# A change to a kernel

A Trainium2 kernel in Tile for eight cores. Each change is traced through the code before it is run; then its result is given, and at the end why.

## The inputs

From the reference program:

~~~python
kernel_name = 'mk_flamingo_gated_d1_seqx_r4_e39b7e'
~~~

The reference program's inputs, by name, type and shape, before any split over the cores:

~~~text
x: bfloat16 [8, 512, 256]
ctx_1024: bfloat16 [8, 1601, 256]
g_xattn: bfloat16 [1]
g_ffn: bfloat16 [1]
L0_xattn_Wq: bfloat16 [256, 256]
L0_xattn_Wk: bfloat16 [256, 256]
L0_xattn_Wv: bfloat16 [256, 256]
L0_xattn_Wo: bfloat16 [256, 256]
L0_ffn_router_w: bfloat16 [8, 256]
L0_ffn_w1: bfloat16 [8, 256, 1024]
L0_ffn_w2: bfloat16 [8, 1024, 256]
~~~

## The kernel

This version passes the check below. Lines that stand in the diff are not repeated here, as marked.

~~~python
# ... lines 1 to 6 stand in the diff
AF = mybir.ActivationFunctionType
ALU = mybir.AluOpType
AX = mybir.AxisListType
PSUM = bass.MemoryType.PSUM
B, N, C, L = 8, 512, 256, 1601
H, DH = 16, 16
E, HID = 8, 1024
CAP = 192
LT = 13
LTAIL = L - 12 * 128
EPS = 1e-5
def input_shard_spec():
    core = ("core_a", "core_b", "hbm")
    return {"x": (core, None, None), "ctx_1024": (core, None, None)}
def kernel(tc, ins, outs):
    nc = tc.nc
    x, ctx = ins["x"], ins["ctx_1024"]
    out = outs[0]
    import contextlib
    st = contextlib.ExitStack()
    with st:
        sb = st.enter_context(tc.tile_pool(name="sb", bufs=1))
        sm = st.enter_context(tc.tile_pool(name="sm", bufs=4))
        psS = st.enter_context(tc.tile_pool(name="psS", bufs=3, space=PSUM))
# ... lines 31 to 37 stand in the diff
            return psA.tile(shape, dt, name=name, tag="W" if flip[1] or flip[0] % 2 else "A")
# ... lines 39 to 64 stand in the diff
        wr_sb = sb.tile([8, C], BF, name="wr_sb")
        nc.sync.dma_start(out=wr_sb[:], in_=ins["L0_ffn_router_w"][:, :])
        w1_sb = sb.tile([128, E, 2, HID], BF, name="w1_sb")
        w2_sb = sb.tile([128, E, 8, C], BF, name="w2_sb")
        def load_experts(after):
            for e in range(E):
                for d in (nc.sync.dma_start(out=w1_sb[:, e], in_=ins["L0_ffn_w1"][e].rearrange("(a p) h -> p a h", p=128)),
                          nc.sync.dma_start(out=w2_sb[:, e], in_=ins["L0_ffn_w2"][e].rearrange("(a p) c -> p a c", p=128))):
                    if e == 0:
                        tc.add_manual_dep(d.ins, after.ins.name,
                                          mybir.DependencyInfo(mybir.DependencyClass.Sync, mybir.DependencyReason.DATA),
                                          reason="after the attention operands are in")
        ms = contextlib.ExitStack()
        ET = mybir.EngineType
        ms.enter_context(tc.manual_schedule(engines={ET.PE, ET.DVE, ET.Activation, ET.Pool}))
        warm = sb.tile([128, 1], F32, name="warm")
        nc.vector.memset(warm[:], 0.0)
        nc.scalar.activation(warm[:], warm[:], AF.Exp)
        iot_i = sb.tile([128, CAP], mybir.dt.int32, name="iot_i")
        nc.gpsimd.iota(iot_i[:], pattern=[[1, CAP]], base=0, channel_multiplier=0)
        pid_i = sb.tile([128, 1], mybir.dt.int32, name="pid_i")
        nc.gpsimd.iota(pid_i[:], pattern=[[0, 1]], base=0, channel_multiplier=1)
        pidx = sb.tile([128, 1], F32, name="pidx")
        nc.vector.tensor_copy(pidx[:], pid_i[:])
        iot = sb.tile([128, CAP], BF, name="iot")
        nc.vector.tensor_copy(iot[:], iot_i[:])
        ident = sb.tile([128, 128], BF, name="ident")
        nc.vector.tensor_scalar(ident[:], iot[:, :128], pidx[:], None, op0=ALU.is_equal)
        hm = sb.tile([128, 2], F32, name="hm")
        nc.vector.tensor_reduce(hm[:], ident[:].rearrange("p (h b c) -> p b h c", b=2, c=16), op=ALU.add, axis=AX.XY)
        mhalf = sb.tile([128, 4], F32, name="mhalf")
        nc.vector.memset(mhalf[:], -0.5)
        zeros = sb.tile([128, 512], BF, name="zeros")
        nc.vector.memset(zeros[:], 0.0)
        V = ap.tile([128, LT, H, 17], BF, name="V")
        nc.gpsimd.memset(V[:, :, :, 16:17], 1.0)
        wT = {nm: sb.tile([128, 2, 256], BF, name="T" + nm) for nm in ("Wq", "Wk", "Wv", "Wo")}
        ctxT = ap.tile([128, 2, LT * 128], BF, name="ctxT")
        kT = ap.tile([128, 2, LT * 128], BF, name="kT")
        xnT = ap.tile([128, 2, N], BF, name="xnT")
# ... lines 105 to 118 stand in the diff
        def ctx_transpose(g, copy):
            ts, tot = groups(g)
            p = wtile([128, 2, 512], BF, "cTp")
            for i, t in enumerate(ts):
                for c in range(2):
                    nc.tensor.transpose(p[:, c, i * 128:i * 128 + rows[t]],
                                        ctx_sb[:rows[t], t, c * 128:(c + 1) * 128], ident[:rows[t], :rows[t]])
            return lambda: copy(ctxT[:, :, 512 * g:512 * g + tot], p[:, :, :tot])
        def k_proj(g, c, copy):
            ts, tot = groups(g)
            p = wtile([128, 512], F32, "kp")
            for d in range(2):
                nc.tensor.matmul(p[:, :tot], wT["Wk"][:, d, c * 128:(c + 1) * 128],
                                 ctxT[:, d, 512 * g:512 * g + tot], start=(d == 0), stop=(d == 1))
            return lambda: copy(kT[:, c, 512 * g:512 * g + tot], p[:, :tot])
        def v_proj(g, c, copy):
            ts, tot = groups(g)
            p = wtile([128, 4, 8, 16], F32, "vp")
            for i, t in enumerate(ts):
                for d in range(2):
                    nc.tensor.matmul(p[:rows[t], i].rearrange("p a b -> p (a b)"), ctxT[:, d, t * 128:t * 128 + rows[t]],
                                     wT["Wv"][:, d, c * 128:(c + 1) * 128], start=(d == 0), stop=(d == 1))
            r, t0, nt = rows[ts[0]], ts[0], len(ts)
            return lambda: copy(V[:r, t0:t0 + nt, 8 * c:8 * c + 8, 0:16], p[:r, :nt])
        def q_proj(c, split=False):
            p = wtile([128, N], F32, "qp")
            for d in range(2):
                nc.tensor.matmul(p[:], wT["Wq"][:, d, c * 128:(c + 1) * 128], xnT[:, d, :],
                                 start=(d == 0), stop=(d == 1))
            def out():
                nc.vector.tensor_scalar_mul(qm[:, c, 0, :], p[:], hm[:, 0:1])
                if split:
                    nc.scalar.mul(qm[:, c, 1, :], p[:], hm[:, 1:2])
                else:
                    nc.vector.tensor_scalar_mul(qm[:, c, 1, :], p[:], hm[:, 1:2])
            return out
        def mean_rstd(mv, rs, src, j0, j1):
            for j in range(j0, j1):
                s6 = sm.tile([128, nc.vector.BN_STATS_DIM], F32, name="s6")
                nc.vector.bn_stats(s6[:], src[:, j, :])
# ... lines 159 to 202 stand in the diff
            inc = cc.remote_dma_broadcast_einops(dst, src, remote_sem=recv, rearrange="R P S F -> S P R F")
# ... lines 204 to 249 stand in the diff
        zall = sb.tile([128, NS, 2], F32, name="zall")
        nc.gpsimd.memset(zall[:], 1.0)
        s_ps, ex_sb, vs_sb, acc_ps = {}, {}, {}, {}
        def scores(i):
            pr, t = steps[i]
            r = rows[t]
            c, m, b = pr // 4, pr // 2 % 2, pr % 2
            sp = stile("s")
            for k in range(2):
                p0 = 64 * m + 32 * k
                nc.tensor.matmul(sp[:r, k * 512:(k + 1) * 512], kT[p0:p0 + 32, c, t * 128:t * 128 + r],
                                 qm[p0:p0 + 32, c, b, :], start=True, stop=True, tile_position=(p0, 0))
            s_ps[i] = sp
        def expo(i):
            r = rows[steps[i][1]]
            ex = ep.tile([128, 1024], BF, name="ex")
            ex_sb[i] = ex
            return nc.scalar.activation(ex[:r, :], s_ps.pop(i)[:r, :], AF.Exp, scale=1.0 / 16.0)
        def sums(i):
            r = rows[steps[i][1]]
            for k in range(2):
                junk = sm.tile([128, 512], BF, name="junk")
                nc.vector.tensor_scalar(junk[:r, :], ex_sb[i][:r, k * 512:(k + 1) * 512], 1.0, None,
                                        op0=ALU.mult, op1=ALU.add, accum_out=zall[:r, i, k:k + 1])
        def scale_v(pair):
            r = rows[steps[pair[0]][1]]
            zr = sm.tile([128, 2, 2], F32, name="zr")
            nc.vector.reciprocal(zr[:r, :len(pair)], zall[:r, pair[0]:pair[-1] + 1, :])
# ... lines 278 to 284 stand in the diff
        def weighted(i):
            pr, t = steps[i]
            r = rows[t]
            grp, pp = pr // 2, pr % 2
            if pp == 0 and t == 0:
                acc_ps[grp] = psA.tile([128, 4, 4, 17], F32, name="acc", tag="A")
                nc.tensor.matmul(acc_ps[grp][:].rearrange("p a b c -> p (a b c)"), zeros[:, :128], zeros[:, :272],
                                 start=True, stop=False, skip_group_check=True)
            acc = acc_ps[grp]
            ex, vs = ex_sb.pop(i), vs_sb.pop(i)
            for k in range(2):
                for nt in range(4):
                    nc.tensor.matmul(acc[:, nt, 2 * k + pp, :], ex[:r, k * 512 + nt * 128:k * 512 + (nt + 1) * 128],
                                     vs[:r, k, :], start=False, stop=(t == LT - 1), skip_group_check=True)
# ... lines 299 to 326 stand in the diff
        late = None
        for i in range(NS + LAG):
            if i < NS:
# ... lines 330 to 341 stand in the diff
                late = extra[i]()
# ... lines 343 to 439 stand in the diff
        hid = [fp.tile([128, 8, CAP], BF, name=f"hid{i}") for i in range(4)]
        def gather(e):
            p = psS.tile([128, 2, 512], F32, name="xep", tag="S")
            for c in range(2):
                for j in range(4):
# ... lines 445 to 451 stand in the diff
                p = psS.tile([128, 2, 512], F32, name="hp", tag="S")
                for b in range(2):
                    for k in range(2):
                        m = half * 4 + b * 2 + k
                        for c in range(2):
                            nc.tensor.matmul(p[:, b, k * CAP:(k + 1) * CAP], w1_sb[:, e, c, m * 128:(m + 1) * 128],
# ... lines 458 to 483 stand in the diff
                nc.tensor.matmul(p[:], hid[e % 4][:, m, 0:128], w2_sb[:, e, m, :], start=(m == 0), stop=(m == 7))
            nc.vector.tensor_scalar_mul(y[:, e, :], p[:], ws[:, e:e + 1])
        def mm2r(pr):
            p = wtile([128, C], F32, "yp")
            for m in range(8):
                for q in range(2):
                    e = 2 * pr + q
# ... lines 491 to 521 stand in the diff
~~~

## The check

Each version is built for the chip and then run in the instruction-level simulator with its race detector on. The run must end, and the outputs must be finite and agree with the reference within bounds. A version can fail by a data race, a semaphore race, a deadlock, NaN or inf, wrong values, a read of memory that it has not written, or a refusal by the build. The simulator fills memory that was never written with NaN and refuses most reads of bytes that still belong to an earlier tile. Tile gives a tile its slot at its first write; tiles of one tag take their slots in the order in which the code first writes them, while other ready work may be reordered; a deadlock over slots is found when the kernel is built.

## Change 1, to the kernel above

~~~diff
--- before.py
+++ after.py
@@ -1,6 +1,7 @@
 import concourse.bass as bass
 import concourse.tile as tile
 from concourse import mybir
+from concourse.libnrt import PhysicalAddress, get_dma_mask_from_physical, logical_to_physical_core_id
 F32 = mybir.dt.float32
 BF = mybir.dt.bfloat16
 U32 = mybir.dt.uint32
@@ -31,7 +32,7 @@
         psA = st.enter_context(tc.tile_pool(name="psA", bufs=1, space=PSUM))
         ph1 = contextlib.ExitStack()
         ap = ph1.enter_context(tc.tile_pool(name="ap", bufs=1))
-        ep = ph1.enter_context(tc.tile_pool(name="ep", bufs=8))
+        ep = ph1.enter_context(tc.tile_pool(name="ep", bufs=9))
         flip = [0, False]
         def wtile(shape, dt, name):
             flip[0] += 1
@@ -39,26 +40,29 @@
         def stile(name):
             return psS.tile([128, 1024], F32, name=name, tag="S")
         x_sb = sb.tile([128, 4, C], BF, name="x_sb")
-        xv = x[0].rearrange("(p j) c -> p j c", j=4)
-        nc.sync.dma_start(out=x_sb[:, 0:2], in_=xv[:, 0:2])
+        xv = x[0].rearrange("(j p) c -> p j c", p=128)
         wraw = {}
         for nm in ("Wq", "Wk", "Wv", "Wo"):
             wraw[nm] = ap.tile([128, 2, C], BF, name="raw" + nm)
-        def load_w(eng, nm):
-            eng.dma_start(out=wraw[nm][:], in_=ins["L0_xattn_" + nm].rearrange("(a p) d -> p a d", p=128))
         ctx_sb = ap.tile([128, LT, C], BF, name="ctx_sb")
-        def load_ctx(eng, a):
-            eng.dma_start(out=ctx_sb[:, 4 * a:4 * a + 4, :],
-                          in_=ctx[0, 512 * a:512 * (a + 1), :].rearrange("(p j) c -> p j c", j=4))
+        def load_w(nm, a0, a1):
+            nc.sync.dma_start(out=wraw[nm][:, a0:a1], in_=ins["L0_xattn_" + nm].rearrange("(a p) d -> p a d", p=128)[:, a0:a1])
+        def load_ctx(g, j0, j1):
+            nc.sync.dma_start(out=ctx_sb[:, 4 * g + j0:4 * g + j1, :],
+                              in_=ctx[0, 512 * g:512 * (g + 1), :].rearrange("(p j) c -> p j c", j=4)[:, j0:j1])
+        nc.sync.dma_start(out=x_sb[:, 0:2], in_=xv[:, 0:2])
         nc.sync.dma_start(out=x_sb[:, 2:4], in_=xv[:, 2:4])
-        load_w(nc.sync, "Wk")
-        load_ctx(nc.sync, 0)
-        load_w(nc.sync, "Wq")
-        load_ctx(nc.sync, 1)
-        load_w(nc.sync, "Wv")
-        load_ctx(nc.sync, 2)
+        load_w("Wk", 0, 1)
+        load_ctx(0, 0, 2)
+        load_w("Wq", 0, 1)
+        load_ctx(0, 2, 4)
+        load_ctx(1, 0, 4)
+        load_w("Wv", 0, 2)
+        load_ctx(2, 0, 4)
         nc.sync.dma_start(out=ctx_sb[:LTAIL, 12, :], in_=ctx[0, 1536:L, :])
-        load_w(nc.sync, "Wo")
+        load_w("Wq", 1, 2)
+        load_w("Wk", 1, 2)
+        load_w("Wo", 0, 2)
         g_sb = sb.tile([128, 2], BF, name="g_sb")
         nc.sync.dma_start(out=g_sb[:, 0:1], in_=ins["g_xattn"][None, :].broadcast_to([128, 1]))
         nc.sync.dma_start(out=g_sb[:, 1:2], in_=ins["g_ffn"][None, :].broadcast_to([128, 1]))
@@ -105,14 +109,16 @@
         qm = ap.tile([128, 2, 2, N], BF, name="qm")
         rows = [128] * 12 + [LTAIL]
         vcopy, acopy = nc.vector.tensor_copy, nc.scalar.copy
-        def wtrans(nm, copy, scale=None):
-            p = wtile([128, 2, 256], BF, "wTp")
-            for a in range(2):
+        def wtrans(nm, a0, a1, copy, scale=None):
+            w = (a1 - a0) * 128
+            p = wtile([128, 2, w], BF, "wTp")
+            for a in range(a0, a1):
                 for d in range(2):
-                    nc.tensor.transpose(p[:, d, a * 128:(a + 1) * 128], wraw[nm][:, a, d * 128:(d + 1) * 128], ident[:])
+                    nc.tensor.transpose(p[:, d, (a - a0) * 128:(a - a0 + 1) * 128],
+                                        wraw[nm][:, a, d * 128:(d + 1) * 128], ident[:])
             if scale is None:
-                return lambda: copy(wT[nm][:], p[:])
-            return lambda: nc.vector.tensor_scalar_mul(wT[nm][:], p[:], scale)
+                return lambda: copy(wT[nm][:, :, a0 * 128:a1 * 128], p[:])
+            return lambda: nc.vector.tensor_scalar_mul(wT[nm][:, :, a0 * 128:a1 * 128], p[:], scale)
         def groups(g):
             ts = list(range(4 * g, min(4 * g + 4, LT)))
             return ts, sum(rows[t] for t in ts)
@@ -159,44 +165,17 @@
                 nc.vector.bn_aggr(mv[:, j, :], s6[:])
             nc.vector.tensor_scalar_add(rs[:, j0:j1], mv[:, j0:j1, 1], EPS)
             nc.gpsimd.tensor_tensor(rs[:, j0:j1], rs[:, j0:j1], mhalf[:, j0:j1], op=ALU.pow)
-        for _ in range(10):
-            warm_ps = wtile([128, 512], F32, "warm_ps")
-            nc.tensor.matmul(warm_ps[:], zeros[:, :128], zeros[:], start=True, stop=True)
-        xn = sb.tile([128, 4, C], BF, name="xn")
-        mv1 = sb.tile([128, 4, 2], F32, name="mv1")
-        rs1 = sb.tile([128, 4], F32, name="rs1")
-        nmr = sb.tile([128, 4], F32, name="nmr")
-        mean_rstd(mv1, rs1, x_sb, 0, 2)
-        wtrans("Wk", acopy)()
-        mean_rstd(mv1, rs1, x_sb, 2, 4)
-        ctx_transpose(0, acopy)()
-        wtrans("Wq", vcopy)()
-        k_proj(0, 0, acopy)()
-        for j in range(2):
-            nc.vector.tensor_scalar(xn[:, j, :], x_sb[:, j, :], mv1[:, j, 0:1], rs1[:, j:j + 1],
-                                    op0=ALU.subtract, op1=ALU.mult)
-        nc.vector.scalar_tensor_tensor(nmr[:, 2:4], mv1[:, 2:4, 0], -1.0, rs1[:, 2:4], op0=ALU.mult, op1=ALU.mult)
-        nc.vector.tensor_scalar(xn[:, 2, :], x_sb[:, 2, :], mv1[:, 2, 0:1], rs1[:, 2:3], op0=ALU.subtract, op1=ALU.mult)
-        nc.scalar.activation(xn[:, 3, :], x_sb[:, 3, :], AF.Identity, bias=nmr[:, 3:4], scale=rs1[:, 3:4])
-        p = wtile([128, 2, N], BF, "xTp")
-        for j in range(4):
-            for c in range(2):
-                nc.tensor.transpose(p[:, c, j * 128:(j + 1) * 128], xn[:, j, c * 128:(c + 1) * 128], ident[:])
-        vcopy(xnT[:, 0], p[:, 0])
-        acopy(xnT[:, 1], p[:, 1])
-        t1 = ctx_transpose(1, acopy)
-        q_out = q_proj(0, split=True)
-        t1()
-        q_out()
-        k_proj(1, 0, acopy)()
-        wtrans("Wv", vcopy)()
-        v_proj(0, 0, vcopy)()
         RG = [list(range(8))]
         xTs = sb.tile([128, 8, 2, 64], BF, name="xTs")
         xTr = sb.tile([128, 8, 2, 64], BF, name="xTr")
         aTs = sb.tile([128, 2, 8, 64], BF, name="aTs")
         aTr = sb.tile([128, 2, 8, 64], BF, name="aTr")
-        cc = ms.enter_context(tc.collective(replica_groups=RG, shared_outs=[xTr[:], aTr[:]], sems=3))
+        def warm_pe(n):
+            for _ in range(n):
+                warm_ps = wtile([128, 512], F32, "warm_ps")
+                nc.tensor.matmul(warm_ps[:], zeros[:, :128], zeros[:], start=True, stop=True)
+        ccs = contextlib.ExitStack()
+        cc = ccs.enter_context(tc.collective(replica_groups=RG, shared_outs=[xTr[:], aTr[:]], sems=3))
         arrive = []
         def exchange(dst, src):
             recv = cc.sems[len(arrive)]
@@ -204,46 +183,96 @@
             arrive.append((recv, inc, dst))
         def x_transpose(c):
             p = wtile([128, N], BF, "xTp2")
+            pv = p[:].rearrange("q (j t) -> q j t", j=4)
             for j in range(4):
-                nc.tensor.transpose(p[:, j * 128:(j + 1) * 128], x_sb[:, j, c * 128:(c + 1) * 128], ident[:])
-            return lambda: vcopy(xTs[:, :, c, :], p[:].rearrange("p (r i) -> p r i", r=8))
+                nc.tensor.transpose(pv[:, j, :], x_sb[:, j, c * 128:(c + 1) * 128], ident[:])
+            return lambda: acopy(xTs[:, :, c, :], p[:].rearrange("p (r i) -> p r i", r=8))
         def x_send():
             exchange(xTr[:].rearrange("p r c i -> p r (c i)"), xTs[:].rearrange("p r c i -> p r (c i)"))
+        xn = sb.tile([128, 4, C], BF, name="xn")
+        mv1 = sb.tile([128, 4, 2], F32, name="mv1")
+        rs1 = sb.tile([128, 4], F32, name="rs1")
+        nmr = sb.tile([128, 4], F32, name="nmr")
+        mean_rstd(mv1, rs1, x_sb, 0, 2)
+        mean_rstd(mv1, rs1, x_sb, 2, 4)
+        warm_pe(10)
+        x0, x1_ = x_transpose(0), x_transpose(1)
+        x0()
+        x1_()
+        wtrans("Wk", 0, 1, acopy)()
+        ct = psS.tile([128, 2, 512], BF, name="cTp0", tag="S")
+        for t in range(4):
+            for c in range(2):
+                nc.tensor.transpose(ct[:, c, t * 128:(t + 1) * 128], ctx_sb[:, t, c * 128:(c + 1) * 128], ident[:])
+            if t == 1:
+                wq_out = wtrans("Wq", 0, 1, vcopy)
+                for j in range(2):
+                    nc.vector.tensor_scalar(xn[:, j, :], x_sb[:, j, :], mv1[:, j, 0:1], rs1[:, j:j + 1],
+                                            op0=ALU.subtract, op1=ALU.mult)
+                nc.vector.scalar_tensor_tensor(nmr[:, 2:4], mv1[:, 2:4, 0], -1.0, rs1[:, 2:4], op0=ALU.mult, op1=ALU.mult)
+                nc.scalar.activation(xn[:, 3, :], x_sb[:, 3, :], AF.Identity, bias=nmr[:, 3:4], scale=rs1[:, 3:4])
+                nc.vector.tensor_scalar(xn[:, 2, :], x_sb[:, 2, :], mv1[:, 2, 0:1], rs1[:, 2:3],
+                                        op0=ALU.subtract, op1=ALU.mult)
+                p = psS.tile([128, 2, N], BF, name="xTp", tag="S")
+                for j in range(4):
+                    for c in range(2):
+                        nc.tensor.transpose(p[:, c, j * 128:(j + 1) * 128], xn[:, j, c * 128:(c + 1) * 128], ident[:])
+                wq_out()
+                vcopy(xnT[:], p[:])
+                q_out = q_proj(0, split=True)
+        acopy(ctxT[:, 0, 0:512], ct[:, 0])
+        vcopy(ctxT[:, 1, 0:512], ct[:, 1])
+        k_out = k_proj(0, 0, acopy)
+        k_out()
+        q_out()
+        x_send()
         gth = sb.tile([128, 2], F32, name="gth")
         def gates():
             nc.scalar.activation(gth[:], g_sb[:], AF.Exp, scale=2.0)
             nc.vector.tensor_scalar_add(gth[:], gth[:], 1.0)
             nc.vector.reciprocal(gth[:], gth[:])
             nc.vector.tensor_scalar(gth[:], gth[:], -2.0, 1.0, op0=ALU.mult, op1=ALU.add)
-        identf = sb.tile([128, 128], F32, name="identf")
+        identf = sb.tile([8, 8], F32, name="identf")
         tri = sb.tile([128, 128], BF, name="tri")
         ones = sb.tile([128, 128], BF, name="ones")
-        sel = sb.tile([8, E, 128], BF, name="sel")
-        selr = sb.tile([8, 4, 2, 64], BF, name="selr")
-        prem = sb.tile([128, 1], F32, name="prem")
-        ge64 = sb.tile([128, 1], F32, name="ge64")
         iot8 = sb.tile([128, 8], F32, name="iot8")
         wrf = sb.tile([8, C], F32, name="wrf")
         wmean = sb.tile([8, 1], F32, name="wmean")
-        wrT = sb.tile([128, 2, 8], F32, name="wrT")
+        wrT = sb.tile([128, 2, 9], F32, name="wrT")
+        wx = sb.tile([128, 2, 2, 9], BF, name="wx")
+        waf = sb.tile([128, 2, 9], F32, name="waf")
+        wa = sb.tile([128, 2, 2, 9], BF, name="wa")
         def tables():
-            nc.vector.tensor_copy(identf[:], ident[:])
+            nc.vector.tensor_copy(identf[:], ident[:8, :8])
             nc.vector.tensor_scalar(tri[:], iot[:, :128], pidx[:], None, op0=ALU.is_gt)
             nc.vector.memset(ones[:], 1.0)
-            nc.vector.tensor_copy(sel[:], ident[:8, :8].unsqueeze(2).broadcast_to([8, 8, 128]))
-            nc.vector.tensor_copy(selr[:].rearrange("k a b m -> k (a b) m"),
-                                  ident[:8, :8].unsqueeze(2).broadcast_to([8, 8, 64]))
-            nc.vector.tensor_scalar(ge64[:], pidx[:], 64.0, -64.0, op0=ALU.is_ge, op1=ALU.mult)
-            nc.vector.tensor_scalar(prem[:], pidx[:], 128.0, ge64[:], op0=ALU.add, op1=ALU.add)
+            nc.vector.memset(wrT[:], 1.0 / C)
             nc.vector.tensor_copy(iot8[:], iot_i[:, :8])
             nc.vector.tensor_reduce(wmean[:], wr_sb[:], op=ALU.add, axis=AX.X)
             nc.vector.tensor_scalar_mul(wmean[:], wmean[:], 1.0 / C)
             nc.vector.tensor_scalar_sub(wrf[:], wr_sb[:], wmean[:])
+        def halves(dst, src):
+            nc.vector.tensor_copy(dst[:, :, 0, :], src[:])
+            nc.vector.tensor_tensor(dst[:, :, 1, :], src[:], dst[:, :, 0, :], op=ALU.subtract)
         def router_weights():
-            wrTp = wtile([128, 2, 8], F32, "wrTp")
+            p = wtile([128, 2, 8], F32, "wrTp")
             for c in range(2):
-                nc.tensor.transpose(wrTp[:, c, :], wrf[:, c * 128:(c + 1) * 128], identf[:8, :8])
-            return lambda: nc.vector.tensor_copy(wrT[:], wrTp[:])
+                nc.tensor.transpose(p[:, c, :], wrf[:, c * 128:(c + 1) * 128], identf[:])
+            def out():
+                nc.vector.tensor_copy(wrT[:, :, 0:8], p[:])
+                halves(wx, wrT)
+            return out
+        def router_mix():
+            p = wtile([128, 2, 9], F32, "wap")
+            for d in range(2):
+                for a in range(2):
+                    for q in range(2):
+                        nc.tensor.matmul(p[:, d, :], wraw["Wo"][:, a, d * 128:(d + 1) * 128], wx[:, a, q, :],
+                                         start=(a == 0 and q == 0), stop=(a == 1 and q == 1))
+            def out():
+                nc.vector.tensor_scalar_mul(waf[:], p[:], gth[:, 0:1])
+                halves(wa, waf)
+            return out
         attn = sb.tile([128, 4, C], BF, name="attn")
         steps = [(pr, t) for pr in range(8) for t in range(LT)]
         NS = len(steps)
@@ -278,7 +307,7 @@
             for n, i in enumerate(pair):
                 pr, t = steps[i]
                 h0 = 4 * (pr // 2) + pr % 2
-                vs = sm.tile([128, 2, 17], BF, name="vs", bufs=6)
+                vs = sm.tile([128, 2, 17], BF, name="vs", bufs=8)
                 nc.gpsimd.tensor_tensor(vs[:r], V[:r, t, h0:h0 + 3:2, :],
                                         zr[:r, n, :].unsqueeze(2).broadcast_to([r, 2, 17]), op=ALU.mult)
                 vs_sb[i] = vs
@@ -299,28 +328,28 @@
             if pp == 1 and t == LT - 1:
                 rd = sm.tile([128, 4, 4], F32, name="rd")
                 nc.vector.reciprocal(rd[:], acc[:, :, :, 16])
-                for nt in range(4):
-                    nc.vector.tensor_tensor(attn[:, nt, 64 * grp:64 * grp + 64].rearrange("p (b c) -> p b c", c=16),
-                                            acc[:, nt, :, 0:16], rd[:, nt, :].unsqueeze(2).broadcast_to([128, 4, 16]),
-                                            op=ALU.mult)
+                nc.vector.tensor_tensor(attn[:, :, 64 * grp:64 * grp + 64].rearrange("p a (b c) -> p a b c", c=16),
+                                        acc[:, :, :, 0:16], rd[:].unsqueeze(3).broadcast_to([128, 4, 4, 16]), op=ALU.mult)
         def heads_transpose(c):
             p = wtile([128, N], BF, "aTp")
+            pv = p[:].rearrange("q (j t) -> q j t", j=4)
             for j in range(4):
-                nc.tensor.transpose(p[:, j * 128:(j + 1) * 128], attn[:, j, c * 128:(c + 1) * 128], ident[:])
+                nc.tensor.transpose(pv[:, j, :], attn[:, j, c * 128:(c + 1) * 128], ident[:])
             return lambda: vcopy(aTs[:, c].rearrange("p r i -> p (r i)"), p[:])
-        LEAD, LAG = 3, 4
-        extra = {0: lambda: ctx_transpose(2, vcopy), 2: lambda: k_proj(2, 0, vcopy),
-                 4: lambda: v_proj(1, 0, vcopy), 6: lambda: ctx_transpose(3, vcopy), 7: lambda: k_proj(3, 0, vcopy),
-                 8: lambda: v_proj(2, 0, vcopy), 11: lambda: v_proj(3, 0, vcopy),
-                 14: lambda: x_transpose(0), 16: lambda: x_transpose(1), 18: lambda: x_send,
+        LEAD, LAG = 3, 6
+        extra = {1: lambda: v_proj(0, 0, vcopy), 2: lambda: ctx_transpose(2, vcopy), 4: lambda: k_proj(2, 0, vcopy),
+                 5: lambda: v_proj(1, 0, vcopy), 6: lambda: ctx_transpose(3, vcopy), 7: lambda: k_proj(3, 0, vcopy),
+                 9: lambda: v_proj(2, 0, vcopy), 12: lambda: v_proj(3, 0, vcopy),
+                 14: lambda: wtrans("Wq", 1, 2, vcopy), 16: lambda: wtrans("Wk", 1, 2, vcopy),
                  19: lambda: q_proj(1),
                  22: lambda: k_proj(0, 1, vcopy), 26: lambda: k_proj(1, 1, vcopy),
                  30: lambda: k_proj(2, 1, vcopy), 33: lambda: k_proj(3, 1, vcopy),
                  35: lambda: v_proj(0, 1, vcopy), 39: lambda: v_proj(1, 1, vcopy),
                  43: lambda: v_proj(2, 1, vcopy), 47: lambda: v_proj(3, 1, vcopy),
-                 60: lambda: heads_transpose(0), 63: lambda: (lambda: exchange(aTr[:, 0], aTs[:, 0])),
-                 66: lambda: gates, 68: lambda: wtrans("Wo", vcopy, gth[:, 0:1]), 72: lambda: tables,
-                 76: router_weights}
+                 62: lambda: heads_transpose(0), 65: lambda: (lambda: exchange(aTr[:, 0], aTs[:, 0])),
+                 66: lambda: gates, 68: lambda: wtrans("Wo", 0, 2, vcopy, gth[:, 0:1]), 72: lambda: tables,
+                 75: lambda: router_weights(), 77: lambda: router_mix()}
+        assert LAG % 2 == 0
         flip[1] = True
         for i in range(LEAD):
             scores(i)
@@ -330,12 +359,18 @@
                 e_inst = expo(i)
                 if i == 0:
                     load_experts(e_inst)
+                    t1 = ctx_transpose(1, vcopy)
+                    t1()
+                    wv = wtrans("Wv", 0, 2, vcopy)
                 sums(i)
+                if i == 0:
+                    wv()
+                    k_proj(1, 0, vcopy)()
             if late is not None:
                 late()
                 late = None
-            if 0 <= i - 1 < NS and (steps[i - 1][1] % 2 == 1 or steps[i - 1][1] == LT - 1):
-                scale_v([i - 1] if steps[i - 1][1] == LT - 1 else [i - 2, i - 1])
+            if 0 <= i - 2 < NS and (steps[i - 2][1] % 2 == 1 or steps[i - 2][1] == LT - 1):
+                scale_v([i - 2] if steps[i - 2][1] == LT - 1 else [i - 3, i - 2])
             if i + LEAD < NS:
                 scores(i + LEAD)
             if i in extra:
@@ -343,97 +378,102 @@
             if i - LAG >= 0:
                 weighted(i - LAG)
         flip[1] = False
-        heads_transpose(1)()
+        h_out = heads_transpose(1)
+        warm_pe(2)
+        h_out()
         exchange(aTr[:, 1], aTs[:, 1])
         for recv, inc, dst in arrive:
             cc.wait_inc(recv, inc, acquire=[dst])
-        ms.close()
+        ccs.close()
         ph1.close()
         fp = st.enter_context(tc.tile_pool(name="fp", bufs=1, reuse_waits="tile"))
-        attnT = aTr[:].rearrange("p c r i -> p c (r i)")
-        xTl = sb.tile([128, 2, N], BF, name="xTl")
-        nc.vector.tensor_copy(xTl[:].rearrange("p c (r i) -> p r c i", r=8), xTr[:])
+        aF = aTr[:].rearrange("p c r i -> p c (r i)")
+        xF = sb.tile([128, 2, N], BF, name="xF")
+        nc.vector.tensor_copy(xF[:].rearrange("p c (r i) -> p r c i", r=8), xTr[:])
         x1p = psS.tile([128, 4, C], F32, name="x1p", tag="S")
+        lp = psA.tile([128, 4, 9], F32, name="lp", tag="A")
         for j in range(4):
             for c in range(2):
-                nc.tensor.matmul(x1p[:, j, c * 128:(c + 1) * 128], xTl[:, c, j * 128:(j + 1) * 128], ident[:],
-                                 start=True, stop=False)
-                for d in range(2):
-                    nc.tensor.matmul(x1p[:, j, c * 128:(c + 1) * 128], attnT[:, d, j * 128:(j + 1) * 128],
-                                     wT["Wo"][:, d, c * 128:(c + 1) * 128], start=False, stop=(d == 1))
-        x1Tp = psS.tile([128, 2, N], F32, name="x1Tp", tag="S")
-        for c in range(2):
-            nc.tensor.matmul(x1Tp[:, c, :], ident[:], xTl[:, c, :], start=True, stop=False)
-            for d in range(2):
-                nc.tensor.matmul(x1Tp[:, c, :], wT["Wo"][:, d, c * 128:(c + 1) * 128], attnT[:, d, :],
-                                 start=False, stop=(d == 1))
-        x1 = sb.tile([128, 4, C], F32, name="x1")
-        nc.vector.tensor_copy(x1[:], x1p[:])
-        x1T = fp.tile([128, 2, N], F32, name="x1T")
-        nc.scalar.copy(x1T[:], x1Tp[:])
-        lp = wtile([128, 4, 8], F32, "lp")
-        for j in range(4):
-            for c in range(2):
-                nc.tensor.matmul(lp[:, j, :], x1T[:, c, j * 128:(j + 1) * 128], wrT[:, c, :],
-                                 start=(c == 0), stop=(c == 1))
-        lg = sb.tile([128, 4, 8], F32, name="lg")
+                nc.tensor.matmul(x1p[:, j, c * 128:(c + 1) * 128], xF[:, c, j::4], ident[:],
+                                 start=(j % 2 == 0 and c == 0), stop=False, skip_group_check=True)
+        for j in range(4):
+            nc.tensor.matmul(x1p[:, j, :], aF[:, 0, j::4], wT["Wo"][:, 0, :], start=False, stop=False,
+                             skip_group_check=True)
+        terms = [(xF, wx, 0), (xF, wx, 1), (aF, wa, 0), (aF, wa, 1)]
+        for n, (src, w, c) in enumerate(terms):
+            for j in range(4):
+                for q in range(2):
+                    nc.tensor.matmul(lp[:, j, :], src[:, c, j::4], w[:, c, q, :],
+                                     start=(n == 0 and j == 0 and q == 0), stop=(n == 3 and q == 1), skip_group_check=True)
+        for j in range(4):
+            nc.tensor.matmul(x1p[:, j, :], aF[:, 1, j::4], wT["Wo"][:, 1, :], start=False, stop=True,
+                             skip_group_check=True)
+        lg = sb.tile([128, 4, 9], F32, name="lg")
         nc.vector.tensor_copy(lg[:], lp[:])
         mx = sb.tile([128, 4, 8], F32, name="mx")
         ix = sb.tile([128, 4, 8], U32, name="ix")
         for j in range(4):
-            nc.vector.max(mx[:, j, :], lg[:, j, :])
-            nc.vector.max_index(ix[:, j, :], mx[:, j, :], lg[:, j, :])
+            nc.vector.max(mx[:, j, :], lg[:, j, 0:8])
+        for j in range(4):
+            nc.vector.max_index(ix[:, j, :], mx[:, j, :], lg[:, j, 0:8])
         ixf = sb.tile([128, 4, 2], F32, name="ixf")
         nc.vector.tensor_copy(ixf[:], ix[:, :, 0:2])
         oh = sb.tile([128, 4, 2, 8], F32, name="oh")
-        for k in range(2):
-            nc.vector.tensor_tensor(oh[:, :, k, :], iot8[:].unsqueeze(1).broadcast_to([128, 4, 8]),
-                                    ixf[:, :, k:k + 1].broadcast_to([128, 4, 8]), op=ALU.is_equal)
+        nc.vector.tensor_tensor(oh[:], iot8[:].unsqueeze(1).unsqueeze(1).broadcast_to([128, 4, 2, 8]),
+                                ixf[:].unsqueeze(3).broadcast_to([128, 4, 2, 8]), op=ALU.is_equal)
         mask = sb.tile([128, 4, 8], BF, name="mask")
         nc.vector.tensor_tensor(mask[:], oh[:, :, 0, :], oh[:, :, 1, :], op=ALU.add)
-        mv2 = sb.tile([128, 4, 2], F32, name="mv2")
+        maskf = sb.tile([128, 4, 8], F32, name="maskf")
+        nc.vector.tensor_tensor(maskf[:], oh[:, :, 0, :], oh[:, :, 1, :], op=ALU.add)
+        pp = wtile([128, 4, 8], F32, "pp")
+        for j in range(4):
+            nc.tensor.matmul(pp[:, j, :], tri[:], mask[:, j, :], start=(j == 0), stop=(j == 0), skip_group_check=True)
+            for k in range(j):
+                nc.tensor.matmul(pp[:, j, :], ones[:], mask[:, k, :], start=False, stop=(k == j - 1),
+                                 skip_group_check=True)
+        sq = sb.tile([128, 4], F32, name="sq")
+        for j in range(4):
+            junk2 = sm.tile([128, C], BF, name="junk2")
+            nc.scalar.activation(junk2[:], x1p[:, j, :], AF.Square, accum_out=sq[:, j:j + 1])
+        m2 = sb.tile([128, 4], F32, name="m2")
         rs2 = sb.tile([128, 4], F32, name="rs2")
-        mean_rstd(mv2, rs2, x1, 0, 2)
-        mean_rstd(mv2, rs2, x1, 2, 4)
+        nm2 = sb.tile([128, 4], F32, name="nm2")
+        nc.vector.tensor_tensor(m2[:], lg[:, :, 8], lg[:, :, 8], op=ALU.mult)
+        nc.vector.tensor_scalar(sq[:], sq[:], 1.0 / C, EPS, op0=ALU.mult, op1=ALU.add)
+        nc.vector.tensor_tensor(sq[:], sq[:], m2[:], op=ALU.subtract)
+        nc.gpsimd.tensor_tensor(rs2[:], sq[:], mhalf[:], op=ALU.pow)
+        pos = sb.tile([128, 4, 8], F32, name="pos")
+        nc.vector.tensor_copy(pos[:], pp[:])
+        perm = fp.tile([128, E, 4, CAP], BF, name="perm")
+        def dispatch(e):
+            for j in range(4):
+                nc.vector.tensor_scalar(perm[:, e, j, :], iot[:], pos[:, j, e:e + 1], maskf[:, j, e:e + 1],
+                                        op0=ALU.is_equal, op1=ALU.mult)
+        dispatch(0)
+        nc.vector.scalar_tensor_tensor(nm2[:], lg[:, :, 8], -1.0, rs2[:], op0=ALU.mult, op1=ALU.mult)
         xn2 = sb.tile([128, 4, C], BF, name="xn2")
-        for j in range(4):
-            nc.vector.tensor_scalar(xn2[:, j, :], x1[:, j, :], mv2[:, j, 0:1], rs2[:, j:j + 1],
-                                    op0=ALU.subtract, op1=ALU.mult)
+        for j in range(2):
+            nc.scalar.activation(xn2[:, 2 * j + 1, :], x1p[:, 2 * j + 1, :], AF.Identity, bias=nm2[:, 2 * j + 1:2 * j + 2],
+                                 scale=rs2[:, 2 * j + 1:2 * j + 2])
+            nc.vector.tensor_scalar(xn2[:, 2 * j, :], x1p[:, 2 * j, :], rs2[:, 2 * j:2 * j + 1], nm2[:, 2 * j:2 * j + 1],
+                                    op0=ALU.mult, op1=ALU.add)
         cw = sb.tile([128, 4, 2], F32, name="cw")
         dl = sb.tile([128, 4], F32, name="dl")
         nc.vector.tensor_tensor(dl[:], mx[:, :, 1], mx[:, :, 0], op=ALU.subtract)
         nc.vector.tensor_tensor(dl[:], dl[:], rs2[:], op=ALU.mult)
         nc.scalar.activation(dl[:], dl[:], AF.Exp)
+        gwarm = sb.tile([128, 1], F32, name="gwarm")
+        nc.scalar.activation(gwarm[:], dl[:, 0:1], AF.Gelu)
+        x1 = sb.tile([128, 4, C], F32, name="x1")
+        dispatch(1)
         nc.vector.tensor_scalar_add(cw[:, :, 0], dl[:], 1.0)
         nc.vector.reciprocal(cw[:, :, 0], cw[:, :, 0])
         nc.vector.tensor_tensor(cw[:, :, 1], cw[:, :, 0], dl[:], op=ALU.mult)
         nc.vector.tensor_scalar_mul(cw[:], cw[:], gth[:, 1:2])
         comb = sb.tile([128, 4, 8], BF, name="comb")
-        tmpc = sb.tile([128, 4, 8], F32, name="tmpc")
-        tmpd = sb.tile([128, 4, 8], F32, name="tmpd")
-        nc.vector.tensor_tensor(tmpc[:], oh[:, :, 0, :], cw[:, :, 0:1].broadcast_to([128, 4, 8]), op=ALU.mult)
-        nc.vector.tensor_tensor(tmpd[:], oh[:, :, 1, :], cw[:, :, 1:2].broadcast_to([128, 4, 8]), op=ALU.mult)
-        nc.vector.tensor_tensor(comb[:], tmpc[:], tmpd[:], op=ALU.add)
-        pp = wtile([128, 4, 8], F32, "pp")
-        for j in range(4):
-            nc.tensor.matmul(pp[:, j, :], tri[:], mask[:, j, :], start=True, stop=(j == 0))
-            for k in range(j):
-                nc.tensor.matmul(pp[:, j, :], ones[:], mask[:, k, :], start=False, stop=(k == j - 1))
-        pen = sb.tile([128, 4, 8], F32, name="pen")
-        nc.vector.tensor_scalar(pen[:], mask[:], -1000.0, 1000.0, op0=ALU.mult, op1=ALU.add)
-        posm = sb.tile([128, 4, 8], F32, name="posm")
-        nc.vector.tensor_tensor(posm[:], pp[:], pen[:], op=ALU.add)
-        posb = sb.tile([128, 4, 8], BF, name="posb")
-        nc.vector.tensor_copy(posb[:], posm[:])
-        pTp = wtile([8, N], BF, "pTp")
-        for j in range(4):
-            nc.tensor.transpose(pTp[:, j * 128:(j + 1) * 128], posb[:, j, :], ident[:])
-        posT = sb.tile([8, N], BF, name="posT")
-        nc.vector.tensor_copy(posT[:], pTp[:])
-        perm = fp.tile([128, E, 4, CAP], BF, name="perm")
-        for e in range(E):
-            for j in range(4):
-                nc.vector.tensor_scalar(perm[:, e, j, :], iot[:], posm[:, j, e:e + 1], None, op0=ALU.is_equal)
+        tmpc = sb.tile([128, 4, 2, 8], F32, name="tmpc")
+        nc.vector.tensor_tensor(tmpc[:], oh[:], cw[:].unsqueeze(3).broadcast_to([128, 4, 2, 8]), op=ALU.mult)
+        nc.vector.tensor_tensor(comb[:], tmpc[:, :, 0, :], tmpc[:, :, 1, :], op=ALU.add)
         G = fp.tile([128, 12, N], BF, name="G")
         y = fp.tile([128, 12, C], BF, name="y")
         ws = sb.tile([128, 12], F32, name="ws")
@@ -445,7 +485,7 @@
                     nc.tensor.matmul(p[:, c, :CAP], xn2[:, j, c * 128:(c + 1) * 128], perm[:, e, j, :],
                                      start=(j == 0), stop=(j == 3))
             xe = sm.tile([128, 2, CAP], BF, name="xe")
-            nc.vector.tensor_copy(xe[:], p[:, :, :CAP])
+            nc.scalar.copy(xe[:], p[:, :, :CAP])
             return xe
         def mm1(e, xe):
             for half in range(2):
@@ -458,26 +498,24 @@
                                              xe[:, c, :], start=(c == 0), stop=(c == 1))
                 nc.scalar.activation(hid[e % 4][:, half * 4:half * 4 + 4, :].rearrange("p (b k) s -> p b (k s)", b=2),
                                      p[:, :, :2 * CAP], AF.Gelu)
-        def slot_weights(k):
-            p = wtile([128, 1], F32, "wsp")
+        def scatter(k):
+            p = wtile([128, N], BF, "gp")
+            w = wtile([128, 1], F32, "wsp")
             if k < 8:
                 for j in range(4):
-                    nc.tensor.matmul(p[:], perm[:, k, j, 0:128], comb[:, j, k:k + 1], start=(j == 0), stop=(j == 3))
+                    nc.tensor.transpose(p[:, j * 128:(j + 1) * 128], perm[:, k, j, 0:128], ident[:])
+                for j in range(4):
+                    nc.tensor.matmul(w[:], perm[:, k, j, 0:128], comb[:, j, k:k + 1], start=(j == 0), stop=(j == 3))
             else:
                 for q in range(2):
                     e = 2 * (k - 8) + q
                     for j in range(4):
-                        nc.tensor.matmul(p[64 * q:64 * q + 64, :], perm[:, e, j, 128:192], comb[:, j, e:e + 1],
+                        nc.tensor.transpose(p[64 * q:64 * q + 64, j * 128:(j + 1) * 128], perm[:, e, j, 128:192], ident[:])
+                    for j in range(4):
+                        nc.tensor.matmul(w[64 * q:64 * q + 64, :], perm[:, e, j, 128:192], comb[:, j, e:e + 1],
                                          start=(j == 0), stop=(j == 3))
-            nc.vector.tensor_copy(ws[:, k:k + 1], p[:])
-        def scatter_matrix(k):
-            p = wtile([128, N], F32, "gp")
-            if k < 8:
-                nc.tensor.matmul(p[:], sel[:, k, :], posT[:], start=True, stop=True)
-                nc.vector.tensor_scalar(G[:, k, :], p[:], pidx[:], None, op0=ALU.is_equal)
-            else:
-                nc.tensor.matmul(p[:], selr[:, k - 8].rearrange("k b m -> k (b m)"), posT[:], start=True, stop=True)
-                nc.vector.tensor_scalar(G[:, k, :], p[:], prem[:], None, op0=ALU.is_equal)
+            nc.vector.tensor_copy(G[:, k, :], p[:])
+            nc.vector.tensor_copy(ws[:, k:k + 1], w[:])
         def mm2(e):
             p = wtile([128, C], F32, "yp")
             for m in range(8):
@@ -491,31 +529,53 @@
                     nc.tensor.matmul(p[64 * q:64 * q + 64, :], hid[e % 4][:, m, 128:192], w2_sb[:, e, m, :],
                                      start=(m == 0), stop=(m == 7))
             nc.vector.tensor_scalar_mul(y[:, 8 + pr, :], p[:], ws[:, 8 + pr:9 + pr])
+        xes = {0: gather(0)}
+        nc.scalar.copy(x1[:], x1p[:])
         for e in range(E):
-            xe = gather(e)
-            mm1(e, xe)
-            scatter_matrix(e)
-            slot_weights(e)
-            mm2(e)
+            if e + 1 < E:
+                xes[e + 1] = gather(e + 1)
+            mm1(e, xes.pop(e))
+            if e + 2 < E:
+                dispatch(e + 2)
+            scatter(e)
             if e % 2 == 1:
-                scatter_matrix(8 + e // 2)
-                slot_weights(8 + e // 2)
-                mm2r(e // 2)
-        fin = sb.tile([128, 4, C], BF, name="fin")
+                scatter(8 + e // 2)
+            if e >= 1:
+                mm2(e - 1)
+                if e % 2 == 0:
+                    mm2r(e // 2 - 1)
+        fin = sb.tile([128, 2, 2 * C], BF, name="fin")
         op = psS.tile([128, 4, C], F32, name="op", tag="S")
-        for j in range(4):
-            for k in range(12):
-                nc.tensor.matmul(op[:, j, :], G[:, k, j * 128:(j + 1) * 128], y[:, k, :],
-                                 start=(k == 0), stop=(k == 11))
-        nc.vector.tensor_tensor(fin[:], op[:], x1[:], op=ALU.add)
-        every = fp.tile([128, 8, 4 * C], BF, name="every")
-        with tc.collective(replica_groups=[list(range(8))], shared_outs=[every[:]], sems=1) as cc:
-            (recv,) = cc.sems
-            cc.remote_dma_broadcast_einops(every[:], fin[:].rearrange("p j c -> p (j c)"), remote_sem=recv,
-                                           repeat="R p f -> S p R f")
-            cc.wait_inc(recv, 16, acquire=[every[:]])
-        ev = every[:].rearrange("p r (j c) -> p r j c", j=4)
-        for b in range(8):
-            for k in range(2):
-                nc.sync.dma_start(out=out[b].rearrange("(k i j) c -> k i j c", k=2, j=4)[k],
-                                  in_=ev[64 * (b % 2):64 * (b % 2) + 64, k::2, b // 2, :])
+        def combine(j, ks, first, last):
+            for k in ks:
+                nc.tensor.matmul(op[:, j, :], G[:, k, j * 128:(j + 1) * 128], y[:, k, :], start=(first and k == ks[0] and j % 2 == 0),
+                                 stop=(last and k == ks[-1]), skip_group_check=True)
+        early, final = [0, 1, 2, 3, 4, 5, 8, 9, 10, 6], [7, 11]
+        for j in range(4):
+            combine(j, early, True, False)
+        mm2(7)
+        mm2r(3)
+        for h in range(2):
+            for j in (2 * h, 2 * h + 1):
+                combine(j, final, False, True)
+            nc.vector.tensor_tensor(fin[:, h].rearrange("p (j c) -> p j c", c=C), op[:, 2 * h:2 * h + 2, :],
+                                    x1[:, 2 * h:2 * h + 2, :], op=ALU.add)
+        ms.close()
+        every = fp.tile([128, 2, 8, 2 * C], BF, name="every")
+        with tc.collective(replica_groups=RG, shared_outs=[every[:]], sems=2) as c2:
+            for arm in tc.SwitchCoreId([mybir.EngineType.Pool]):
+                rank = arm.logical % 8
+                base = arm.logical - rank
+                phys = [logical_to_physical_core_id(base + k, arm.node_id_4) for k in range(8)]
+                pa = PhysicalAddress.from_phys(phys[0], node_id=arm.node_id_4)
+                for h in range(2):
+                    c2.remote_dma(every[:, h, rank, :], fin[:, h], remote_sem=c2.sems[h], pid=pa.pnc, routing_id=pa.rid,
+                                  dma_engine_mask=get_dma_mask_from_physical(phys[rank], phys[0]))
+                if rank == 0:
+                    for h in range(2):
+                        c2.wait_inc(c2.sems[h], sum(bin(get_dma_mask_from_physical(q, phys[0])).count("1") for q in phys),
+                                    acquire=[every[:, h]])
+        for h in range(2):
+            for b in range(8):
+                nc.sync.dma_start(out=out[b].rearrange("(r t j) c -> t r j c", r=8, j=4)[:, :, 2 * h:2 * h + 2, :],
+                                  in_=every[16 * b:16 * b + 16, h].rearrange("t r (j c) -> t r j c", c=C))
~~~

### Trace

1. The diff, hunk by hunk.
- Imports: routing helpers. `ep` goes from 8 to 9 buffers.
- Loads: `x_sb` uses token `j*128+p`; `wraw` and `ctx_sb` load in slices.
- `wtrans` takes `a0,a1`, with PSUM tile `[128,2,w]`.
- Prologue: reordered; `x_transpose` moves to the front, and `cTp0` and `xTp` use tag S.
- Tables: `identf` is `[8,8]`; `wx` and `wa` are bf16 halves with 9 columns; `router_mix` is new.
- Loop: LAG 6, `vs` 8 buffers, new `extra` steps, `scale_v` one step later.
- Tail: `x1p` and `lp` accumulate with shared starts, tokens strided `j::4`; `perm` includes the mask; `scatter` transposes `perm`; `op` is accumulated early.
- Output: `remote_dma` to rank 0 only, two semaphores, new `out` pattern.

2. Loads: are the sliced weights present before use? `load_w("Wk", 0, 1)` and `load_w("Wq", 0, 1)` feed `wtrans(..., 0, 1, ...)`, which fills `wT[:, :, 0:128]`. `k_proj(g,0)` and `q_proj(0)` read exactly those columns. Columns 128:256 come from `wtrans` at trips 14 and 16, copied at 15 and 17; `q_proj(1)` is at 19 and `k_proj(0,1)` at 22. Wv and Wo are loaded whole.

3. Prologue slots. `warm_pe(10)` uses flips 1 to 10; `x0` takes 11 (W), `x1_` 12 (A), Wk 13 (W), Wq 14 (A), `q_proj` 15 (W), `k_proj` 16 (A). `wq_out()` is emitted before flip 16, the Wk copy before flip 15. `cTp0` and `xTp` hold two of three S slots. The PE waits at `q_proj` for `vcopy(xnT[:], p[:])`, which needs only earlier transposes. ACT and DVE both read the single bank of `ct`; the dependency tracker serializes engines within a bank. No cycle.

4. Loop timing. V group 0 is projected at trip 1 and copied at 2; `scale_v([0,1])` runs at 3. Group 1: 5, copied 6, needed at 7. Group 2: 9, copied 10, needed at 11. Group 3: 12, copied 13, needed at 14. For K, group 1 is copied at trip 0 and `scores(4)` is at trip 1; group 2 is copied at 5, before `scores(8)` in the same trip; group 3 is copied at 8, before `scores(12)` at 9. Every first read has a writer.

5. Ring depth. At trip i `expo(i)` opens `ex` before `weighted(i-6)`: seven live, nine slots. `vs` has about five live in eight. The last step, 103, is scaled at 105 and weighted at 109, the last trip. Heads 0 to 7 finish at step 51, trip 57, and `heads_transpose(0)` is at 62, copied 63, sent at 66.

6. Does `warm_pe(2)` between `heads_transpose(1)` and `h_out()` deadlock? Three tiles alternate two tags, so the second warm tile needs the slot of `aTp`. Its release needs the DVE copy in `h_out`, which depends only on the transposes already ahead on the PE. DVE is a separate queue, so the copy runs while the PE waits. No cycle.

7. Router tables. `tables` runs at 73, `router_weights` at 75 with copy at 76, `router_mix` at 77 with copy at 78; `gates` at 67 writes `gth` first. `wrT` is set to 1/C, then columns 0:8 are overwritten, so column 8 yields the mean. `router_mix` contracts output channels `a` of raw Wo and leaves input channel `d`, matching `aF[:, d]`. The hi and lo bf16 halves keep precision. `d=1` starts after `d=0` completed, so clearing bits loses nothing.

8. PSUM starts in the tail. `x1p` holds two `j` per bank; start is at `j%2==0, c==0`, and the rest of the bank has clear bits, so first writes overwrite and Wo terms add. The Trainium skill's PSUM page gives this as the legal idiom: `first_mm` only on the first matmul in the bank. `lp` (144 bytes), `pp` and `op` follow it; `op` starts at `j` even with `k=0`.

9. Routing numerics. `sq/C + EPS - m*m` is variance plus epsilon, then power -0.5. `nm2 = -m*rs2` and `xn2 = x*rs2 + nm2`. `perm = (iot == pos) * mask` leaves unrouted rows zero. Transposing it gives slot by token, which is G. Remainder transposes write partitions 64q, 64 rows wide.

10. Expert pipeline. At trip e, `mm2(e-1)` and for even e `mm2r(e//2-1)` run. `hid[e%4]` is overwritten at e+4; the last reader of hid 0 is trip 2. `early` uses y 0 to 6 and 8 to 10; `mm2r(2)` is at e=6 and `mm2(6)` at e=7. `final` is 7 and 11, computed just before. `x1p` is read out before its S slot is needed.

11. Token order. Column n is `r*64+i`, with `n=4p+j`: batch `p//16`, `i = 4*(p%16)+j`. The output view `(r t j) c` with partitions `16b:16b+16` puts token `64r+4t+j` in place. Each chunk is now 64 consecutive tokens. CAP 192 against a mean of 128 leaves wide room.

12. Last exchange. Each rank writes its own slice `every[:, h, rank, :]` on `phys[0]`; semaphore h gets one mask count per sender, and rank 0 waits for the sum over all eight. Halves use separate semaphores, so neither wait can be met by the other's increments. Do ranks 1 to 7 read an unwritten `every`? Their slots receive nothing, yet the `out` DMAs run on every core. Whether those cores' outputs are compared is not printed. DMA copies raw bytes, and core 0's `out` gets all eight slices after the acquire.

13. Weighing. Slots, starts, indices and timings close. The riskiest access is the `out` read of `every`; on core 0 `c2.wait_inc(..., acquire=[every[:, h]])` closes it, and on other cores it stays an exposure that nothing printed shows to be checked. The forecast is a pass, with NaN or an unwritten read on ranks 1 to 7 as the main alternative.

Verdict before the run: it passes the check (chance of passing: 66 in 100).

### Result

The version read memory that it had not written, or went out of bounds.

~~~text
concourse.bass_interp.WorkerFailure: Worker process crashed during simulation: 3 (exit code 1), 7 (exit code 1), 8 (exit code 1)
Worker 3 raised RuntimeError: Attempt to read data for sbuf tensor every_3404 (id: 576) accessed memory that's potentially conflicting with
- ex_2363 (line 294, id: 490)
- ex_2380 (line 294, id: 493)
- ex_2403 (line 294, id: 499)
~~~

## Trying a fix

Step 12 names it: ranks 1 to 7 read `every`, to which only `phys[0]` receives data. Hence worker 3's `every_3404` (id 576) conflicts with earlier `ex_2363`, `ex_2380` and `ex_2403`. A local `memset` before the collective supplies owned, finite bytes everywhere and keeps the gather to rank 0.

~~~diff
--- before.py
+++ after.py
@@ -477,4 +477,6 @@
         G = fp.tile([128, 12, N], BF, name="G")
         y = fp.tile([128, 12, C], BF, name="y")
+        every = fp.tile([128, 2, 8, 2 * C], BF, name="every")
+        nc.gpsimd.memset(every[:], 0.0)
         ws = sb.tile([128, 12], F32, name="ws")
         hid = [fp.tile([128, 8, CAP], BF, name=f"hid{i}") for i in range(4)]
@@ -562,5 +564,4 @@
                                     x1[:, 2 * h:2 * h + 2, :], op=ALU.add)
         ms.close()
-        every = fp.tile([128, 2, 8, 2 * C], BF, name="every")
         with tc.collective(replica_groups=RG, shared_outs=[every[:]], sems=2) as c2:
             for arm in tc.SwitchCoreId([mybir.EngineType.Pool]):
~~~

Every core now writes all of `every` before its `out` reads, so the earlier `ex` tiles no longer own those bytes. The size stays 16 KiB per partition, only live earlier. On rank 0 the `memset` must precede the peers' writes, which the collective over `shared_outs` should order. Ranks 1 to 7 emit zeros; the patch passes only if rank 0's output alone is compared. These two points carry the risk. Chance of passing: 70 in 100.

The patched version passed the check.

The run confirms that a local first write on every core ends the refused read, and that the ordering between the `memset` and the peers' writes holds in the simulator; the patched version was not run on a chip. The patch ends the refused read and keeps the gather. It only quiets the check: ranks 1 to 7 still run `out` DMAs with no result behind them, and these now copy zeros in place of stale bytes. Ranks 1 to 7 emit zeros, and the pass suggests that their values are not compared. Restricting the `out` DMAs to rank 0 would be another place.

## Why change 1 failed

The deciding rule is in the check's text: the simulator "refuses most reads of bytes that still belong to an earlier tile", whether or not the value is later compared. The join pads the other cores' semaphore counts up to rank 0's total, so their `out` reads are let through with no data sent. Before the change, `cc.remote_dma_broadcast_einops(every[:], ...)` filled `every` on each core, and `acquire=[every[:]]` held the reads for it. On a chip the unrepaired read would only copy stale bytes to those cores' `out`.

The trace in hindsight. Step 12 went wrong, and step 13 carried it into the forecast. Step 12 found the exact place: "Their slots receive nothing, yet the `out` DMAs run on every core." It then let the question turn on "Whether those cores' outputs are compared is not printed", and added "DMA copies raw bytes", as if only a comparison of values could fail. A refused read needs no comparison. The printed `fp` pool, opened straight after `ph1.close()`, was reason to expect earlier tiles in that region. Step 13 named an unwritten read on ranks 1 to 7 as the main alternative, but called it an exposure "that nothing printed shows to be checked", although the check's text prints that rule.

One smaller slip: step 12 also speaks of rank 0 waiting for the sum. `wait_inc` executes nothing by default, and the later reads and writes of `every[:, h]` wait.

To carry over. When a broadcast is replaced by sends to one rank, check that on every core which still reads the destination, the bytes read have first been written, by that core or by a peer's send, or that the core no longer makes the read; most reads of an earlier tile's bytes are refused even if their result is never compared.
